# A change to a kernel

A Trainium2 kernel in Tile. Each change is traced through the code before it is run; then its result is given, and at the end why.

## The inputs

From the reference program:

~~~python
kernel_name = 'mk_macaron_d4_jaxref_r8_46a4c3'
~~~

The reference program's inputs, by name, type and shape:

~~~text
L0_attn_x: float32 [2, 1024, 128]
L0_attn_log_A: float32 [128]
L0_attn_B_w: float32 [128, 128]
L0_attn_B_b: float32 [128]
L0_attn_C_w: float32 [128, 128]
L0_attn_C_b: float32 [128]
L0_ffn_cn_w1: float32 [128, 128]
L0_ffn_cn_b1: float32 [128]
L0_ffn_cn_w2: float32 [128, 64]
L0_ffn_cn_b2: float32 [64]
L0_ffn_cn_w3: float32 [64, 32]
L0_ffn_cn_b3: float32 [32]
L0_ffn_cn_w4: float32 [32, 1]
L0_ffn_cn_b4: float32 [1]
L0_ffn_gc_w1: float32 [128, 64]
L0_ffn_gc_b1: float32 [64]
L0_ffn_gc_w2: float32 [64, 32]
L0_ffn_gc_b2: float32 [32]
L0_ffn_gc_w3: float32 [32, 1]
L0_ffn_gc_b3: float32 [1]
L0_ffn_adaptive_range: float32 [1]
L1_attn_Wq: float32 [128, 128]
L1_attn_bq: float32 [128]
L1_attn_Wk: float32 [128, 128]
L1_attn_bk: float32 [128]
L1_attn_Wv: float32 [128, 128]
L1_attn_bv: float32 [128]
L1_attn_Wo: float32 [128, 128]
L1_attn_bo: float32 [128]
L1_ffn_router_w: float32 [128, 8]
L1_ffn_up_w: float32 [7, 128, 512]
L1_ffn_gate_w: float32 [7, 128, 512]
L1_ffn_down_w: float32 [7, 512, 128]
L1_ffn_shared_up_w: float32 [128, 512]
L1_ffn_shared_gate_w: float32 [128, 512]
L1_ffn_shared_down_w: float32 [512, 128]
L2_attn_norm_w: float32 [128]
L2_attn_norm_b: float32 [128]
L2_attn_qkv_w: float32 [384, 128]
L2_attn_qkv_b: float32 [384]
L2_attn_proj_w: float32 [128, 128]
L2_attn_proj_b: float32 [128]
L2_ffn_w1_w: float32 [512, 128]
L2_ffn_w1_s: float32 [512]
L2_ffn_w2_w: float32 [512, 128]
L2_ffn_w2_s: float32 [512]
L2_ffn_h1_w: float32 [512, 512]
L2_ffn_h1_s: float32 [512]
L2_ffn_h2_w: float32 [512, 512]
L2_ffn_h2_s: float32 [512]
L2_ffn_w3_w: float32 [128, 512]
L2_ffn_w3_s: float32 [128]
L3_attn_norm1_w: float32 [128]
L3_attn_norm2_w: float32 [128]
L3_attn_g_wq: float32 [128, 128]
L3_attn_g_kv_down: float32 [128, 32]
L3_attn_g_k_up: float32 [32, 32]
L3_attn_g_v_up: float32 [32, 32]
L3_attn_g_wo: float32 [128, 128]
L3_attn_l_wq: float32 [128, 128]
L3_attn_l_wk: float32 [128, 32]
L3_attn_l_wv: float32 [128, 32]
L3_attn_l_wo: float32 [128, 128]
L3_ffn_Wg: float32 [128, 32]
L3_ffn_W1: float32 [32, 128, 64]
L3_ffn_W2: float32 [32, 64, 128]
L3_ffn_W3: float32 [32, 128, 64]
L3_ffn_Ws1: float32 [128, 128]
L3_ffn_Ws2: float32 [128, 128]
L3_ffn_Ws3: float32 [128, 128]
~~~

## The kernel

This version passes the check below. Parts that the changes do not touch are left out, as marked.

~~~python
from contextlib import ExitStack
import numpy as np
import concourse.bass as bass
import concourse.tile as tile
from concourse import bass_utils, mybir
from concourse.bass import ds, ts
F32 = mybir.dt.float32
F32R = mybir.dt.float32r
BF16 = mybir.dt.bfloat16
I32 = mybir.dt.int32
AF = mybir.ActivationFunctionType
ALU = mybir.AluOpType
# ... lines 13 to 15 left out
T = 2048
NT = 16
D = 128
CH = 4
LN_EPS = 1e-5
NB = 22
# ... lines 22 to 27 stand in the diff
    def add(self, name, a):
        a = np.asarray(a)
        if a.ndim == 1:
            a = a[:, None]
        self.at[name] = (self.n, a.shape[0], a.shape[1])
        self.parts.append(a)
        self.n += a.shape[1]
    def array(self):
        out = np.zeros((128, self.n), np.float32)
        for (o, r, c), a in zip(self.at.values(), self.parts):
            out[:r, o : o + c] = a
        return out
def rep(v, rows=128):
    return np.ascontiguousarray(np.broadcast_to(np.asarray(v).reshape(1, -1), (rows, np.asarray(v).size)))
def host_layout(i):
# ... lines 43 to 74 left out
    packs["pa"] = a
# ... lines 76 to 105 left out
    e.add("nb", f["L2_attn_norm_b"])
    e.add("wqk", f["L2_attn_qkv_w"][:256].T)
    e.add("bqk", rep(f["L2_attn_qkv_b"][:256]))
# ... lines 109 to 133 left out
    n.add("go", f["L3_attn_g_wo"])
    n.add("lqkv", np.concatenate([f["L3_attn_l_wq"][:, hq], f["L3_attn_l_wk"][:, hk], f["L3_attn_l_wv"]], axis=1))
    n.add("lo", f["L3_attn_l_wo"])
    for key, base in (("grope", 1000000.0), ("lrope", 10000.0)):
# ... lines 138 to 141 left out
        n.add(key, cs.reshape(8, 128, 16).transpose(1, 0, 2).reshape(128, 128))
# ... lines 143 to 147 left out
    def hid(w):
# ... lines 149 to 153 left out
    extra = {"ident": np.eye(128, dtype=np.float32), "l1up": cols(up), "l1gate": cols(gate), "l1down": hid(down)}
    extra["l2w"] = np.concatenate(
        [f["L2_ffn_w1_w"].T, f["L2_ffn_w2_w"].T]
        + [hid(np.ascontiguousarray(f[f"L2_ffn_{n}_w"].T)) for n in ("h1", "h2", "w3")],
        axis=1,
    )
    def pairs(w):
        return w.reshape(16, 2, 128, 64).transpose(2, 0, 3, 1).reshape(128, 2048)
    w1, w3 = pairs(f["L3_ffn_W1"]), pairs(f["L3_ffn_W3"])
    w2 = f["L3_ffn_W2"].reshape(16, 2, 64, 128).transpose(2, 1, 0, 3).reshape(128, 2048)
    parts = [w[:, 512 * g : 512 * g + 512] for g in range(4) for w in (w1, w3, w2)]
    extra["l3w"] = np.concatenate(parts + [f["L3_ffn_Ws1"], f["L3_ffn_Ws3"], f["L3_ffn_Ws2"]], axis=1)
    arrays = {n: p.array() for n, p in packs.items()}
# ... lines 167 to 172 stand in the diff
        self.const = self.pool("const", 1)
        self.st = self.pool("st", 4)
        self.lnp = self.pool("lnp", 1)
        self.uid = 0
        self.pool_copy = False
        self.side = self.l1cx = self.l2cx = self.l3cx = self.nacx = self.hl = self.akcx = None
        self.work, self.rest = "left", "right"
    def mark(self, label):
        pass
    def tp(self, name, bufs, **k):
        if k.get("space") is not DRAM:
# ... lines 184 to 187 left out
    def psum(self, shape=(128, 512), dt=F32, tag="ps", bufs=None):
        self.uid += 1
        bufs = self.ps_bufs if bufs is None else bufs
        return self.ps.tile(list(shape), dt, name=f"{tag}_{self.uid}", tag=tag, bufs=bufs)
    def t(self, pool, tag, shape, dt=F32, bufs=None):
        self.uid += 1
        k = {} if bufs is None else {"bufs": bufs}
        return pool.tile(list(shape), dt, name=f"{tag}_{self.uid}", tag=tag, **k)
    def load_pack(self, pool, name, engines=None):
# ... lines 197 to 199 left out
        def get(key):
            o, r, c = self.at[name][key]
            return tl[:r, o : o + c]
        return get
    def setup(self):
        nc = self.nc
        self.X = self.const.tile([128, NT, D], F32, name="X")
        xv = self.ins["x"].rearrange("(t p) d -> p t d", p=128)
        for c in range(CH):
            nc.scalar.dma_start(self.X[:, 4 * c : 4 * c + 4, :], xv[:, 4 * c : 4 * c + 4, :])
        self.ident = self.const.tile([128, 128], F32, name="ident")
        nc.sync.dma_start(self.ident, self.ins["ident"])
    def finish(self):
        ov = self.out.rearrange("(t p) d -> p t d", p=128)
        for c in range(CH):
            self.nc.sync.dma_start(ov[:, 4 * c : 4 * c + 4, :], self.X[:, 4 * c : 4 * c + 4, :])
    def rsqrt_steps(self, v, n, eps, mul=1.0):
        V = self.nc.vector
# ... lines 218 to 240 left out
    def all(self, steps):
        while True:
            try:
                next(steps)
# ... lines 245 to 248 left out
    def ln_steps(self, x, n, out):
        V = self.nc.vector
        st = self.t(self.st, "ln_st", [128, n, 6])
        mv = self.t(self.st, "ln_mv", [128, n, 2])
        for i in range(n):
            yield "V", 202, 0
            V.bn_stats(st[:, i, :], x[:, i, :])
        for i in range(n):
            yield "V", 75, 0
            V.bn_aggr(mv[:, i, :], st[:, i, :])
        r = yield from self.rsqrt_steps(mv[:, :, 1], n, LN_EPS)
        for i in range(n):
            yield "V", 256, 0
            V.tensor_scalar(out[:, i, :], x[:, i, :], mv[:, i, 0:1], r[:, i : i + 1], ALU.subtract, ALU.mult)
    def ln_tok(self, *a):
        self.all(self.ln_steps(*a))
    def timed(self, *streams, spare=()):
        free, now = {}, 0
        live = [[0, next(s, self), s, 0] for s in streams] + [[0, ("P", 0), s, 0] for s in spare]
        while True:
# ... lines 269 to 274 left out
            live = [r for r in live if r[1] is not self]
            if all(r[2] in spare for r in live):
                return
            at, _, i = min((max(r[0], free.get(r[1][0], 0)), r[3], i) for i, r in enumerate(live) if r[1] is not None)
            r = live[i]
            eng, took = r[1][:2]
# ... lines 281 to 290 left out
    def ln_T(self, c):
        y = self.t(self.lnp, "ln_y", [128, 4, D])
        self.ln_tok(self.X[:, 4 * c : 4 * c + 4, :], 4, y)
        return self.transposes(y, 4)
    def l0_prep(self, c):
        nc = self.nc
        A = self.A = self.load_pack(c, "pa")
# ... lines 298 to 305 left out
        sg = c.tile([128, 1], F32, name="l0_sg")
# ... lines 307 to 313 left out
    def l0_turned(self, P, b, k, engine="A", sums=None):
        c = 2 * b + k
        ln = self.t(P, f"ln{c}", [128, 4, D])
# ... lines 317 to 321 left out
        self.nc.scalar.activation(y, p, AF.Copy, accum_out=sums)
        return y
    def l0_ffn(self, P, b, k, sh):
        nc, A = self.nc, self.A
        mm = nc.tensor.matmul
        V, S = nc.vector, nc.scalar
# ... lines 328 to 335 left out
        for cyc in range(3):
            sw = tile("S", [128, 512])
# ... lines 338 to 345 left out
            if cyc == 0 and k == 1:
# ... lines 347 to 354 left out
                g1 = self.t(self.st, "l0_g1", [64, 1])
# ... lines 356 to 396 left out
            base = tile("ln", [128, 4, D]).rearrange("p t d -> p (t d)")
# ... lines 398 to 406 left out
        xs = self.X[:, 4 * c : 4 * c + 4, :].rearrange("p n f -> p (n f)")
        yield "V", 600
        V.scalar_tensor_tensor(xs, p, 0.5, xs, ALU.mult, ALU.add)
    def l0_attn(self, P, b, k, sh):
        nc, A = self.nc, self.A
        mm = nc.tensor.matmul
        c = 2 * b + k
        y = yield from self.l0_turned(P, b, k)
        xs = self.X[:, 4 * c : 4 * c + 4, :]
# ... lines 416 to 432 left out
        xs = xs.rearrange("p n f -> p (n f)")
        yield "V", 600
        nc.vector.tensor_tensor(xs, xs, q, ALU.add)
    def l0(self):
# ... lines 437 to 441 left out
        with self.tp("l0w", 1) as W, self.tp("l0", 1) as P:
# ... lines 443 to 452 left out
            def loads():
                for _ in pre:
                    yield "D", 5000
            E = mybir.EngineType
            with self.tc.manual_schedule(engines={E.PE, E.Activation, E.DVE}):
                self.timed(loads(), *(chunk(b, k) for b in range(2) for k in range(2)))
    def tick(self):
        if self.side is not None and next(self.side, self) is self:
            self.side = None
    def rush(self):
        while self.side is not None:
            self.tick()
# ... lines 465 to 468 left out
    def split(self, hi, lo, src, hi_eng, lo_eng):
        if hi_eng is self.nc.scalar:
            hi_eng.copy(hi, src)
        else:
            hi_eng.tensor_copy(hi, src)
        lo_eng.tensor_tensor(lo, src, hi.bitcast(F32), ALU.subtract)
    def mm3(self, out, wh, wl, xh, xl, start=True, stop=True):
        mm = self.nc.tensor.matmul
        mm(out, wh, xh, start=start, stop=False)
        mm(out, wh, xl, start=False, stop=False)
        mm(out, wl, xh, start=False, stop=stop)
# ... lines 480 to 482 left out
        P = self.l1cx.enter_context(self.tp("l1w", 1, side=side))
# ... lines 484 to 509 left out
        P = self.l1cx.enter_context(self.tp("l1w2", 1, side=side))
# ... lines 511 to 521 left out
    def l1_heads(self, side, keep=2):
        P = self.l1hP = self.l1cx.enter_context(self.tp("l1h", 1, side=side))
        self.lgs = P.tile([128, NT, 8], F32, name="lgs")
        self.hl, self.l1keep = {}, keep
    def l1_head(self, c, tiles=None):
        nc, P = self.nc, self.l1hP
        y, yt = tiles or (self.t(P, "y", [128, 4, D], bufs=1), self.t(P, "yt", [128, 512], bufs=1))
# ... lines 529 to 534 left out
        Q = P if c < self.l1keep else self.l1aP
        yh = Q.tile([128, 512], F32R, name=f"yh{c}")
        yl = Q.tile([128, 512], F32R, name=f"yl{c}")
# ... lines 538 to 547 left out
        self.hl[c] = yh, yl
    def l1_ffn(self, then=None):
        nc = self.nc
        mm = nc.tensor.matmul
        V = nc.vector
# ... lines 553 to 561 left out
        with ExitStack() as cx:
# ... lines 563 to 613 left out
                nb = P1.tile([128, 8], F32, name="nb")
                yield "V", 200
                V.tensor_reduce(nb, cmp, AX.X, ALU.add)
                end = P1.tile([128, 8], F32, name="end")
# ... lines 618 to 688 left out
                src = P1.tile([128, NB], I32, name="src")
# ... lines 690 to 697 left out
                be = P1.tile([1, NB, 7], F32, name="be")
# ... lines 699 to 783 left out
            def turn(j, r, h):
                hp = self.transposes(h, 4)
                ht = self.t(P, "ht", [128, 512])
                nc.scalar.copy(ht, hp)
                return j, r, ht
# ... lines 789 to 807 left out
            def loads():
                for _ in ups:
                    yield "D", 3000
            heads = [self.l1_head(c) for c in range(CH) if c not in hl]
            self.timed(loads(), *heads, route(), spare=(every,))
            got, hid, ready = [fetch(0), fetch(1)], [], []
# ... lines 814 to 850 left out
        P = self.akcx.enter_context(self.tp("ak", 1, side="right"))
# ... lines 852 to 856 left out
    def l1_attn(self):
        nc = self.nc
        mm = nc.tensor.matmul
        V, S = nc.vector, nc.scalar
        S1, S2, AV, PT, LAG = 3, 3, 1, 9, 116
        self.pool_copy = False
        with ExitStack() as cx:
# ... lines 864 to 879 left out
            sg = P1.tile([128, 8, 2, 4, 32], F32, name="stg")
# ... lines 881 to 887 left out
            def qkv(b):
                qk = self.t(P, "qk", [128, 8, 256])
                qks[b] = qk
                vp = vps[b]
                for c in range(2):
                    yp = self.ln_T(2 * b + c)
# ... lines 894 to 922 left out
            def prep(u, parts=1):
                b, g = u // 4, u % 4
                kp = kpads[u % 2]
                src = qks[b].rearrange("p t (w h d) -> p t w h d", w=2, d=8)[:, :, :, 4 * g : 4 * g + 4, :]
# ... lines 927 to 979 left out
            def pass2(u):
# ... lines 981 to 984 left out
                for a in range(2):
                    av = self.psum(tag="av", bufs=AV)
                    end = 512 * a + 512
# ... lines 988 to 1035 left out
            first = (n for u in range(8) for n in pass1(u))
# ... lines 1037 to 1039 left out
            ahead, last, done = (v for it in (q0, p0) for v in it), 0, 0
            while at2 < 8 * 144:
                if at1 < 8 * 144 and at1 - at2 < (30 if at2 < 40 else LAG):
                    u, at = at1 // 144, at1 % 144
                    if at1 == 40 or (at == 0 and u):
                        self.weave(ahead)
                        ahead, last, done = (prep(u + 1) if u < 7 else iter(())), at1, 0
# ... lines 1047 to 1050 left out
                    elif at1 - last >= (10 if done < 6 else 6) and (done < 6 or at > LAG + 8):
                        last = at1
# ... lines 1053 to 1071 left out
        V = self.nc.vector
# ... lines 1073 to 1084 left out
    def proj_tok(self, P, o, t0, w, bias=None, X=None):
# ... lines 1086 to 1088 left out
        nc.scalar.copy(oT, p)
        xs = (self.X if X is None else X)[:, t0 : t0 + 4, :]
        if bias is not None:
            nc.gpsimd.tensor_tensor(xs, xs, bias.unsqueeze(1).to_broadcast([128, 4, 128]), ALU.add)
# ... lines 1093 to 1095 left out
        xf = xs.rearrange("p n f -> p (n f)")
        nc.vector.tensor_tensor(xf, xf, q, ALU.add)
    def feat_out(self, P, yT, c, X=None):
        p = self.transposes(yT.rearrange("p (n f) -> p n f", f=128), 4)
        xs = (self.X if X is None else X)[:, 4 * c : 4 * c + 4, :].rearrange("p n f -> p (n f)")
        self.nc.vector.tensor_tensor(xs, xs, p, ALU.add)
    def l2_first(self, side):
        nc = self.nc
        self.l2cx = ExitStack()
        P = self.l2cx.enter_context(self.tp("l2w", 1, side=side))
        self.H = self.load_pack(P, "ph")
        self.E = self.load_pack(P, "pe")
        s3 = P.tile([128, 1], F32, name="l2s3")
        nc.gpsimd.tensor_scalar(s3, self.H("w3s"), 0.5, None, ALU.mult)
        self.l2s3 = s3
        self.w2 = P.tile([128, 5632], F32R, name="l2W")
        self.ne2 = P.tile([128, 11], F32, name="l2ne")
        self.lossy = P.tile([1, 1], I32, name="l2lossy")
        def steps():
            for i in range(11):
# ... lines 1116 to 1118 left out
                nc.scalar.copy(h, t)
                nc.vector.tensor_tensor(t, t, h.bitcast(F32), ALU.not_equal)
                nc.vector.tensor_reduce(self.ne2[:, i : i + 1], t, AX.X, ALU.max)
                yield
            m = P.tile([128, 1], F32, name="l2m")
            nc.vector.tensor_reduce(m, self.ne2, AX.X, ALU.max)
            p = self.psum()
            nc.tensor.transpose(p[0:1, 0:128], m, self.ident)
            n = P.tile([1, 1], F32, name="l2n")
            nc.vector.tensor_reduce(n, p[0:1, 0:128], AX.X, ALU.max)
            nc.vector.tensor_copy(self.lossy, n)
            yield
        return steps()
    def l2(self):
# ... lines 1133 to 1138 left out
        lossy = nc.values_load(
            self.lossy[0:1, 0:1], min_val=0, max_val=1, skip_runtime_bounds_check_because="the maximum of zeros and ones"
        )
        with self.tc.If(lossy == 0) as cmp:
# ... lines 1143 to 1147 left out
    def l2_arm(self, lossy):
        nc = self.nc
        V, S = nc.vector, nc.scalar
        H = self.H
        with ExitStack() as cx:
            WH, WL = self.w2, None
            if lossy:
                PW = cx.enter_context(self.tp("l2w2", 1, side="right"))
                WL = PW.tile([128, 5632], F32R, name="l2WL")
                for o in range(0, 5632, 512):
                    w = slice(o, o + 512)
                    t = self.t(PW, "t", [128, 512], bufs=2)
                    nc.sync.dma_start(t, self.ins["l2w"][:, w])
# ... lines 1161 to 1251 stand in the diff
        mm = nc.tensor.matmul
        def ps():
            return self.psum(tag="pa", bufs=2)
        hT = self.t(P, "hT", [128, 1024], bufs=1)
        sp = self.psum(tag="sp", bufs=1)
        for c in range(2):
# ... lines 1258 to 1317 stand in the diff
        P = self.l3P = self.l3cx.enter_context(self.tp("l3w", 1, side=side))
        self.M = self.load_pack(P, "pm")
        ltf = P.tile([128, 128], F32, name="ltf")
        nc.gpsimd.memset(ltf, 1.0)
        nc.gpsimd.affine_select(
# ... lines 1323 to 1331 left out
        self.gD = [dp.tile([32, 512], F32, name=f"gates{c}") for c in range(CH)]
        self.routed, self.w3 = {}, {}
# ... lines 1334 to 1337 left out
    def l3_steps(self, P, g):
        nc = self.nc
        H, L, n = self.w3[g]
        for o in range(0, 3 * n, 512):
            w = min(512, 3 * n - o)
            t = self.t(P, "ld", [128, 512], bufs=3)
            nc.sync.dma_start(t[:, :w], self.ins["l3w"][:, 1536 * g + o : 1536 * g + o + w])
            lo = nc.vector if o // 512 % 2 else nc.gpsimd
            self.split(H[:, o : o + w], L[:, o : o + w], t[:, :w], nc.scalar, lo)
            yield
    def l3_room(self, c):
        self.routed[c] = [self.t(self.l3P, f"y{x}", [128, 512], F32R, bufs=2) for x in "hl"]
    def l3_route(self, c, ps, P=None):
        nc, M, P = self.nc, self.M, P or self.l3P
        V, S = nc.vector, nc.scalar
# ... lines 1353 to 1367 stand in the diff
        l3 = lg[:, 0:128].rearrange("p (t e) -> p t e", e=32)
        def sm(tag, shape=(128, 4, 32), dt=F32):
            return self.t(P, tag, list(shape), dt, bufs=1)
# ... lines 1371 to 1420 stand in the diff
    def l3_ffn(self, then=iter(())):
        nc = self.nc
        V, S = nc.vector, nc.scalar
        mm = nc.tensor.matmul
        if not self.l3cx:
            self.l3_first("left")
            self.weave(self.l3_steps(self.l3P, 0))
        with ExitStack() as cx:
            PW = cx.enter_context(self.tp("l3w2", 1, side="left"))
            P = cx.enter_context(self.tp("l3b", 2, side="right"))
            for g in range(1, 5):
                self.l3_room3(PW, g)
            self.side = (v for g in range(1, 5) for v in self.l3_steps(PW, g))
            def weights(e, k):
                H, L, n = self.w3[e // 4]
                w = slice(n * k + 128 * (e % 4), n * k + 128 * (e % 4) + 128)
                return H[:, w], L[:, w]
            acc = {}
            gates = {}
            def gate(n):
                c, e = divmod(n, 17)
                if c < CH and e < 16:
# ... lines 1443 to 1445 left out
            def hidden(c, e):
                yh, yl = self.routed[c]
                h1 = self.psum(tag="h13", bufs=4)
                self.mm3(h1, *weights(e, 0), yh, yl)
                h3 = self.psum(tag="h13", bufs=4)
                self.mm3(h3, *weights(e, 1), yh, yl)
                sg = self.t(P, "sg", [128, 512], bufs=3)
                S.activation(sg, h1, AF.Silu)
                h = self.t(P, "h", [128, 512], bufs=3)
                if e < 16:
                    V.tensor_tensor(sg, sg, gates.pop(17 * c + e), ALU.mult)
                V.tensor_tensor(h, sg, h3, ALU.mult)
                hh = self.t(P, "hh", [128, 512], F32R, bufs=3)
                hl = self.t(P, "hl", [128, 512], F32R, bufs=3)
                self.split(hh, hl, h, S, nc.gpsimd)
                return c, e, hh, hl
            def result(c, e, hh, hl):
                if e == 0:
                    acc[c] = self.psum(tag="acc", bufs=1)
                self.mm3(acc[c], *weights(e, 2), hh, hl, start=(e == 0), stop=(e == 16))
                if e == 16:
                    yT = self.t(P, "yT", [128, 512], bufs=1)
                    S.activation(yT, acc[c], AF.Copy, scale=0.5)
# ... lines 1469 to 1475 stand in the diff
                gate(n)
            lag = []
            for c in range(CH):
                ahead = route(c + 1) if c + 1 < CH and c + 1 not in self.routed else iter(())
                for e in range(17):
                    lag.append(hidden(c, e))
                    gate(17 * c + e + GATES - 1)
                    if len(lag) > 2:
                        result(*lag.pop(0))
                    if e > 2:
                        next(ahead, None)
                    if e % 3 and 17 * c + e > 20:
                        next(then, None)
                    self.tick()
                for _ in ahead:
# ... lines 1491 to 1493 left out
            for _ in then:
# ... lines 1495 to 1497 left out
    def l3_attn_first(self, side):
        nc = self.nc
        V = nc.vector
        self.nacx = ExitStack()
        P = self.naP = self.nacx.enter_context(self.tp("na0", 1, side=side))
        N = self.N = self.load_pack(P, "pn")
        self.sg = P.tile([128, 4, 5, 4, 32], F32, name="sg")
        nc.gpsimd.memset(self.sg, 0.0)
        self.nb = [self.l3_batch(P, 0)]
# ... lines 1507 to 1514 left out
    def l3_batch(self, P, b):
        nc = self.nc
        R = P.tile([128, 8, D], F32, name=f"R{b}")
# ... lines 1518 to 1523 left out
    def l3_heads(self, n, b):
        nc, N, P, sg = self.nc, self.N, self.naP, self.sg
        V, S = nc.vector, nc.scalar
        mm = nc.tensor.matmul
        rope = N("lrope" if n else "grope").rearrange("p (t w d) -> p t w d", t=8, w=2)
        R, kp, vp, qs = self.nb[b]
        def tile(tag, shape):
            return self.t(P, tag, shape, bufs=1)
        for c in range(2):
            r4 = R[:, 4 * c : 4 * c + 4, :]
            if n == 0:
                self.ln_tok(self.X[:, 8 * b + 4 * c : 8 * b + 4 * c + 4, :], 4, r4)
# ... lines 1536 to 1546 left out
            a = tile("a", [128, 4, D])
            V.tensor_tensor(a, r4, rs.unsqueeze(2).to_broadcast([128, 4, D]), ALU.mult)
            yield
            yp = self.transposes(a, 4)
            y = tile("y", [128, 512])
            S.copy(y, yp)
            qk = tile("qk", [128, 4, 160])
            yield
            for i in range(4):
# ... lines 1556 to 1558 left out
                S.copy(vp[:, ti, 0:36].rearrange("p (h d) -> p h d", d=9)[:, :, 0:8], p[:, 160:192].rearrange("p (h d) -> p h d", d=8))
# ... lines 1560 to 1600 left out
    def l3_attn(self):
        nc = self.nc
        V, S = nc.vector, nc.scalar
        mm = nc.tensor.matmul
# ... lines 1605 to 1608 left out
        N = self.N
        with ExitStack() as cx:
# ... lines 1611 to 1626 left out
            def out(n, b, g, av, a):
                ot = ots[n, b]
                self.attn_half(P, av, ot[:, 4 * a : 4 * a + 4], g, V if n == 0 else S)
                if g == 3:
                    R = self.nb[b][0]
                    self.proj_tok(P, ot[:, 4 * a : 4 * a + 4, :], 4 * a, N("lo" if n else "go"), X=R)
                    if n:
                        t0 = 8 * b + 4 * a
                        xs = self.X[:, t0 : t0 + 4, :]
# ... lines 1636 to 1639 left out
            def whole(b, g):
                if g == 0:
                    ots[0, b] = self.t(P, "ot", [128, 8, 128])
                _, kp, _, qs = self.nb[b]
                for a in range(2):
                    av = self.psum(tag="av", bufs=AV)
                    end = 512 * a + 512
                    for kc in range(4 * a + 3, -1, -1):
                        n = min(end - 128 * kc, 512)
                        w = max(n, 256)
                        pts = []
                        for j in range(4):
                            p = self.psum(tag="s2", bufs=S2)
                            mm(p[:, 0:w], kp[:, g, 128 * kc : 128 * kc + 128], qs[:, j, end - w : end], start=True, stop=True)
                            pt = self.t(P, "pt", [128, 512], bufs=10)
                            S.activation(pt[:, 0:n], p[:, w - n : w], AF.Exp, scale=sc)
# ... lines 1656 to 1665 left out
                            pts.append(pt)
# ... lines 1667 to 1669 left out
                        owed.append(
# ... lines 1671 to 1674 left out
                    owed.append(lambda av=av, a=a: out(0, b, g, av, a))
            def near(b, g):
                if g == 0:
                    ots[1, b] = self.t(P, "ot", [128, 8, 128])
                _, kp, _, qs = self.nb[b]
                avs = {}
                for kc in range(7, -1, -1):
# ... lines 1682 to 1687 left out
                    for jj in range(2):
# ... lines 1689 to 1698 left out
                        S.activation(half, p.rearrange("p (w q) -> p w q", w=2)[:, :, o : o + n], AF.Exp, scale=sc)
# ... lines 1700 to 1706 left out
                    for a in (1, 0):
                        lo, hi = max(q0, 512 * a), min(512 * a + 512, q0 + n)
                        if lo < hi:
                            owed.append(
# ... lines 1711 to 1714 left out
                        if kc == 3 * a:
                            owed.append(lambda av=avs[a], a=a: out(1, b, g, av, a))
            def beside(main, it, every):
                for k, _ in enumerate(main):
                    if k % every == every - 1:
                        next(it, None)
                    self.tick()
                for _ in it:
                    pass
            S2, AV, KEEP = 4, 2, 2
            beside((v for g in range(4) for v in whole(0, g)), self.l3_heads(0, 1), 7)
            settle()
            beside((v for g in range(4) for v in whole(1, g)), self.l3_heads(1, 0), 7)
            settle()
            beside((v for g in range(4) for v in near(0, g)), self.l3_heads(1, 1), 2)
# ... lines 1730 to 1736 stand in the diff
        self.nacx.close()
        self.nacx = None
STAGES = ["l0", "l1_ffn", "l1_attn", "l1_ffn2", "l2", "l3_ffn1", "l3_attn", "l3_ffn"]
def build(tc, ins, out, at, stages=None):
    with ExitStack() as ctx:
        net = Net(tc, ctx, ins, out, at)
        net.setup()
        for s in STAGES if stages is None else stages:
            with net.tp("ps", 1, space=PSUM) as net.ps:
                net.ps_bufs = {"l1_attn": 1, "l2": 5, "l3_ffn": 3, "l3_ffn1": 3, "l3_attn": 2}.get(s, 8)
# ... lines 1747 to 1751 left out
def kernel(**inputs):
    import concourse.bacc as bacc
    from concourse.bass_utils import run_bass_kernel_spmd
    arrays, at = host_layout(inputs)
# ... lines 1756 to 1761 left out
    out = nc.dram_tensor("out_0_dram", (T, D), F32, kind="ExternalOutput").ap()
    with tile.TileContext(nc) as tc:
        build(tc, ins, out, at)
    r = run_bass_kernel_spmd(nc, [feeds], core_ids=[0])
    return r.results[0]["out_0_dram"].reshape(np.asarray(inputs["L0_attn_x"]).shape)
~~~

## The check

Each version is built for the chip and then run in the instruction-level simulator with its race detector on. The run must end, and the outputs must be finite and agree with the reference within bounds. A version can fail by a data race, a semaphore race, a deadlock, NaN or inf, wrong values, a read of memory that it has not written, or a refusal by the build. The simulator fills memory that was never written with NaN and refuses most reads of bytes that still belong to an earlier tile. Tile gives a tile its slot at its first write; tiles of one tag take their slots in the order in which the code first writes them, while other ready work may be reordered; a deadlock over slots is found when the kernel is built.

## Change 1, to the kernel above

~~~diff
--- before.py
+++ after.py
@@ -22,6 +22,7 @@
 LATENCY = 127
 START = 7700, 7700, 11700, 13700
 GATES = 4
+PAIRS = 14
 class Pack:
     def __init__(self):
         self.at, self.parts, self.n = {}, [], 0
@@ -167,6 +168,76 @@
     arrays.update(extra)
     arrays["x"] = f["L0_attn_x"].reshape(T, D)
     return arrays, {n: p.at for n, p in packs.items()}
+class Step:
+    def __init__(self, prio, after, eng=None, ns=0, fn=None, gen=None, take=(), give=()):
+        self.prio, self.after = prio, [a for a in after if a is not None]
+        self.eng, self.ns, self.fn, self.gen, self.take, self.give = eng, ns, fn, gen, take, give
+        self.at = self.end = None
+class Plan:
+    def __init__(self):
+        self.steps, self.prio = [], 0
+    def ring(self, size):
+        return {"size": size, "taken": []}
+    def buffer(self, ring):
+        return {"ring": ring, "readers": 0, "free": None}
+    def add(self, eng, ns, fn, after=(), take=(), give=(), prio=None):
+        for g in give:
+            g["readers"] += 1
+        self.steps.append(Step(self.prio if prio is None else prio, after, eng, ns, fn, None, take, give))
+        return self.steps[-1]
+    def chain(self, gen, after=(), prio=None):
+        self.steps.append(Step(self.prio if prio is None else prio, after, gen=gen))
+        return self.steps[-1]
+    def ready(self, s):
+        if s.at is None:
+            if any(a.end is None for a in s.after):
+                return None
+            s.at = max((a.end + LATENCY for a in s.after), default=0)
+            if s.gen:
+                self.go(s)
+        t = s.at
+        for g in s.take:
+            size, taken = g["ring"]["size"], g["ring"]["taken"]
+            if len(taken) >= size:
+                old = taken[len(taken) - size]["free"]
+                if old is None:
+                    return None
+                t = max(t, old)
+        return t
+    def go(self, s):
+        for n in s.gen:
+            if n is not None:
+                s.eng, s.ns = n[:2]
+                return
+        s.end = s.at
+    def run(self):
+        free = {}
+        while self.steps:
+            best = None
+            for s in self.steps:
+                t = self.ready(s)
+                if t is not None:
+                    key = max(t, free.get(s.eng, 0)), s.prio
+                    if best is None or key < best[0]:
+                        best = key, s
+            assert best is not None, "no step can be taken"
+            (t, _), s = best
+            if s.end is None:
+                end = free[s.eng] = t + s.ns
+                for g in s.take:
+                    g["ring"]["taken"].append(g)
+                if s.gen:
+                    s.at = end + LATENCY
+                    self.go(s)
+                else:
+                    s.fn()
+                    s.end = end
+                for g in s.give:
+                    g["readers"] -= 1
+                    if not g["readers"]:
+                        g["free"] = end
+            if s.end is not None:
+                self.steps.remove(s)
 class Net:
     def __init__(self, tc, ctx, ins, out, at):
         self.tc, self.nc, self.ctx, self.ins, self.out, self.at = tc, tc.nc, ctx, ins, out, at
@@ -1161,91 +1232,141 @@
                     nc.gpsimd.tensor_tensor(WL[:, w], t, WH[:, w].bitcast(F32), ALU.subtract)
             P = cx.enter_context(self.tp("l2b", 2 - lossy, side="left"))
             PA = cx.enter_context(self.tp("l2c", 2 - lossy, side="left"))
-            self.side = self.l3_steps(self.l3P, 0)
-            def hl(src):
-                h = self.t(P, "hh", [128, 512], F32R, bufs=10 - lossy)
-                l = self.t(P, "hl", [128, 512], F32R, bufs=10 - lossy)
-                self.split(h, l, src, V, V)
-                return h, l
-            def part(o, xs, off, stride, ks, n):
-                mm = nc.tensor.matmul
-                for k in ks:
-                    w = slice(off + k * stride, off + k * stride + 128)
-                    xh, xl = xs[k]
-                    mm(o, WH[:, w], xh, start=(k == 0), stop=False)
+            plan = Plan()
+            banks = plan.ring(self.ps_bufs)
+            pairs, fs, sgs = plan.ring(PAIRS - 5 * lossy), plan.ring(3), plan.ring(3)
+            mm = nc.tensor.matmul
+            def bank():
+                return plan.buffer(banks)
+            def take(g):
+                g["tile"] = self.psum()
+                return g["tile"]
+            def pair():
+                return plan.buffer(pairs)
+            def take_pair(g):
+                h, l = (self.t(P, f"h{x}", [128, 512], F32R, bufs=PAIRS - 5 * lossy) for x in "hl")
+                g["tile"] = h, l
+                return h
+            part_ns = 640 if lossy else 427
+            def part(g, x, w, first, last, after, **k):
+                def fn():
+                    o = take(g) if first else g["tile"]
+                    xh, xl = x["tile"]
+                    mm(o, WH[:, w], xh, start=first, stop=False)
                     if lossy:
                         mm(o, WL[:, w], xh, start=False, stop=False)
-                    mm(o, WH[:, w], xl, start=False, stop=(k == n - 1))
-            hid = {}
-            def first(m):
-                yp = self.ln_T(m % CH)
-                y = self.t(P, "y", [128, 512])
-                S.copy(y, yp)
-                xs = [hl(y)]
-                hid[m] = []
+                    mm(o, WH[:, w], xl, start=False, stop=last)
+                return plan.add("P", part_ns, fn, after, take=[g] if first else [], give=[x], **k)
+            def cut(x, f, src, after, give):
+                def fn():
+                    h, l = x["tile"]
+                    V.tensor_tensor(l, src(), h.bitcast(F32), ALU.subtract)
+                return plan.add("V", 600, fn, after, give=give)
+            def col(w):
+                return slice(w, w + 128)
+            def first(m, after):
+                c, ln = m % CH, [None]
+                def norm():
+                    ln[0] = self.t(self.lnp, "ln_y", [128, 4, D])
+                    yield from self.ln_steps(self.X[:, 4 * c : 4 * c + 4, :], 4, ln[0])
+                n = plan.chain(norm(), after)
+                g, x = bank(), pair()
+                def turn():
+                    p = take(g)
+                    for i in range(4):
+                        nc.tensor.transpose(p[:, 128 * i : 128 * i + 128], ln[0][:, i, :], self.ident)
+                n = plan.add("P", 430, turn, [n], take=[g])
+                n = plan.add("A", 570, lambda: S.copy(take_pair(x), g["tile"]), [n], take=[x])
+                n = cut(x, None, lambda: g["tile"], [n], [g])
+                out = []
                 for o in range(4):
-                    g = self.psum()
-                    part(g, xs, 128 * o, 0, (0,), 1)
-                    u = self.psum()
-                    part(u, xs, 512 + 128 * o, 0, (0,), 1)
-                    sg = self.t(P, "sg", [128, 512])
-                    S.activation(sg, g, AF.Silu, scale=H("w1s")[:, o : o + 1])
-                    f = self.t(P, "f", [128, 512], bufs=3)
-                    V.scalar_tensor_tensor(f, u, H("w2s")[:, o : o + 1], sg, ALU.mult, ALU.mult)
-                    hid[m].append(hl(f))
-                    yield
-            def middle(m, nm, off):
-                hs, ns = hid[m], []
-                def end(g, o):
-                    f = self.t(P, "f", [128, 512], bufs=3)
-                    S.activation(f, g, AF.Gelu, scale=H(nm)[:, o : o + 1])
-                    ns.append(hl(f))
-                g0, g1 = self.psum(), self.psum()
-                for o, g in enumerate((g0, g1)):
-                    part(g, hs, off + 128 * o, 512, range(3), 4)
-                    yield
-                for o, g in enumerate((g0, g1)):
-                    part(g, hs, off + 128 * o, 512, (3,), 4)
-                    end(g, o)
-                for o in (2, 3):
-                    g = self.psum()
-                    part(g, hs, off + 128 * o, 512, range(4), 4)
-                    end(g, o)
-                    yield
-                hid[m] = ns
-            def last(m):
-                g = self.psum()
-                part(g, hid[m], 5120, 128, range(4), 4)
-                yo = self.t(P, "yo", [128, 512])
-                S.activation(yo, g, AF.Copy, scale=self.l2s3)
-                yield
-                self.feat_out(P, yo, m % CH)
-                yield
-            def ffns():
-                yield from first(0)
-                for m in range(2 * CH):
-                    yield from middle(m, "h1s", 1024)
-                    yield from middle(m, "h2s", 3072)
-                    if m + 1 < 2 * CH:
-                        yield from first(m + 1)
-                    yield from last(m)
+                    plan.prio += 1
+                    a, b = bank(), bank()
+                    na = part(a, x, col(128 * o), True, True, [n])
+                    nb = part(b, x, col(512 + 128 * o), True, True, [n])
+                    sg, f, y = plan.buffer(sgs), plan.buffer(fs), pair()
+                    def silu(sg=sg, a=a, o=o):
+                        sg["tile"] = self.t(P, "sg", [128, 512], bufs=3)
+                        S.activation(sg["tile"], a["tile"], AF.Tanh, scale=s1[:, o : o + 1])
+                    def gated(sg=sg, a=a):
+                        V.scalar_tensor_tensor(sg["tile"], sg["tile"], 1.0, a["tile"], ALU.add, ALU.mult)
+                    def product(sg=sg, b=b, f=f, o=o):
+                        f["tile"] = self.t(P, "f", [128, 512], bufs=3)
+                        V.scalar_tensor_tensor(f["tile"], b["tile"], s12[:, o : o + 1], sg["tile"], ALU.mult, ALU.mult)
+                    na = plan.add("A", 570, silu, [na], take=[sg])
+                    na = plan.add("V", 660, gated, [na], give=[a])
+                    na = plan.add("V", 660, product, [na, nb], take=[f], give=[b, sg])
+                    na = plan.add("A", 570, lambda y=y, f=f: S.copy(take_pair(y), f["tile"]), [na], take=[y])
+                    out.append((y, cut(y, f, lambda f=f: f["tile"], [na], [f])))
+                return out
+            def middle(hs, nm, off):
+                out = []
+                for o in range(4):
+                    plan.prio += 1
+                    g, n = bank(), None
+                    for k, (x, after) in enumerate(hs):
+                        n = part(g, x, col(off + 128 * o + 512 * k), k == 0, k == 3, [n, after])
+                    f, y = plan.buffer(fs), pair()
+                    def gelu(y=y, g=g, o=o):
+                        S.activation(take_pair(y), g["tile"], AF.Gelu, scale=H(nm)[:, o : o + 1])
+                    def again(f=f, g=g, o=o):
+                        f["tile"] = self.t(P, "f", [128, 512], bufs=3)
+                        S.activation(f["tile"], g["tile"], AF.Gelu, scale=H(nm)[:, o : o + 1])
+                    a = plan.add("A", 570, gelu, [n], take=[y], give=[g])
+                    a = plan.add("A", 570, again, [n, a], take=[f], give=[g])
+                    out.append((y, cut(y, f, lambda f=f: f["tile"], [a], [f])))
+                return out
+            def last(m, hs):
+                g, q, n = bank(), bank(), None
+                plan.prio += 1
+                for k, (x, after) in enumerate(hs):
+                    n = part(g, x, col(5120 + 128 * k), k == 0, k == 3, [n, after])
+                yo = [None]
+                def scaled():
+                    yo[0] = self.t(P, "yo", [128, 512])
+                    S.activation(yo[0], g["tile"], AF.Copy, scale=self.l2s3)
+                def turn():
+                    p = take(q)
+                    for i in range(4):
+                        nc.tensor.transpose(p[:, 128 * i : 128 * i + 128], yo[0][:, 128 * i : 128 * i + 128], self.ident)
+                def add():
+                    c = m % CH
+                    xs = self.X[:, 4 * c : 4 * c + 4, :].rearrange("p n f -> p (n f)")
+                    V.tensor_tensor(xs, xs, q["tile"], ALU.add)
+                n = plan.add("A", 570, scaled, [n], give=[g])
+                n = plan.add("P", 430, turn, [n], take=[q])
+                return plan.add("V", 600, add, [n], give=[q])
+            s1 = self.t(P, "s1", [128, 4])
+            V.tensor_scalar(s1, H("w1s"), 0.5, None, ALU.mult)
+            s12 = self.t(P, "s12", [128, 4])
+            V.tensor_tensor(s12, s1, H("w2s"), ALU.mult)
             def pa():
                 return self.psum(tag="pa", bufs=2)
-            others = {
-                32: self.l2_attn(PA, 0),
-                60: self.l2_attn(PA, 1),
-                74: self.l3_route(0, pa, PA),
-                90: self.l3_route(1, pa, PA),
-            }
-            live = []
-            for n, _ in enumerate(ffns()):
-                if n in others:
-                    live.append(others[n])
-                while live and next(live[0], self) is self:
-                    live.pop(0)
-                self.tick()
-            assert not live
-            self.rush()
+            def loads():
+                for _ in self.l3_steps(self.l3P, 0):
+                    yield "A", 570
+            plan.chain(loads(), prio=1000)
+            ended, attn, route, hs = {}, {}, None, {}
+            for m in range(2 * CH):
+                for k in (m, m + 1):
+                    if k in hs or k == 2 * CH:
+                        continue
+                    plan.prio = 100 * m + (25 if k > m else 0)
+                    hs[k] = first(k, [attn[k // 2 - 2] if k >= CH else None])
+                plan.prio = 100 * m + 20
+                x = middle(hs[m], "h1s", 1024)
+                plan.prio += 10
+                x = middle(x, "h2s", 3072)
+                plan.prio += 10
+                n = last(m, x)
+                if m < CH and m % 2:
+                    attn[m // 2] = plan.chain(self.l2_attn(PA, m // 2), [n, prev], prio=100 * m + 250)
+                if CH <= m < CH + 2:
+                    route = plan.chain(self.l3_route(m - CH, pa, PA), [n, route], prio=100 * m + 350)
+                prev = n
+            E = mybir.EngineType
+            with self.tc.manual_schedule(engines={E.PE, E.Activation, E.DVE}):
+                plan.run()
     def l2_attn(self, P, b):
         nc, E = self.nc, self.E
         V, S = nc.vector, nc.scalar
@@ -1258,60 +1379,72 @@
             t0 = 8 * b + 4 * c
             xs = self.X[:, t0 : t0 + 4, :]
             u = self.t(P, "u", [128, 4, D])
-            self.ln_tok(xs, 4, u)
-            yield
+            yield from self.ln_steps(xs, 4, u)
             w = self.t(P, "w", [128, 4, D])
-            self.ln_tok(u, 4, w)
+            yield from self.ln_steps(u, 4, w)
             nc.gpsimd.tensor_tensor(xs, xs, u, ALU.add)
-            yield
+            yield "P", 430
             p = ps()
             for i in range(4):
                 nc.tensor.transpose(p[:, i * 128 : i * 128 + 128], w[:, i, :], self.ident)
+            yield "V", 600
             V.tensor_scalar(hT[:, 512 * c : 512 * c + 512], p, E("nw"), E("nb"), ALU.mult, ALU.add)
-            yield
-            for i in range(4):
-                p = ps()
-                mm(p[:, 0:256], hT[:, 512 * c + 128 * i : 512 * c + 128 * i + 128], E("wqk"), start=True, stop=True)
-                qk = self.t(P, "qk", [128, 256], bufs=3)
-                V.tensor_tensor(qk, p[:, 0:256], E("bqk"), ALU.add)
-                if i % 2:
-                    yield
-                n = 4 * c + i
-                mm(sp[:, 0:128], qk[:, 0:128], qk[:, 128:256], start=(n == 0), stop=(n == 7))
-        yield
+            qk = {}
+            for i in range(5):
+                if i < 4:
+                    yield "P", 427, 0
+                    p = ps()
+                    mm(p[:, 0:256], hT[:, 512 * c + 128 * i : 512 * c + 128 * i + 128], E("wqk"), start=True, stop=True)
+                if i > 0:
+                    yield "P", 214, 0
+                    n = 4 * c + i - 1
+                    mm(sp[:, 0:128], qk[i - 1][:, 0:128], qk[i - 1][:, 128:256], start=(n == 0), stop=(n == 7))
+                if i < 4:
+                    yield "V", 330
+                    qk[i] = self.t(P, "qk", [128, 256], bufs=3)
+                    V.tensor_tensor(qk[i], p[:, 0:256], E("bqk"), ALU.add)
         mx = self.t(self.st, "l2mx", [128, 1])
+        yield "V", 200
         V.tensor_reduce(mx, sp[:, 0:128], AX.X, ALU.max)
         nm = self.t(self.st, "l2nm", [128, 1])
+        yield "V", 75
         V.tensor_scalar(nm, mx, -1.0 / 32, None, ALU.mult)
         ex = self.t(P, "ex", [128, 128])
         sm = self.t(self.st, "l2sm", [128, 1])
+        yield "A", 250
         S.activation(ex, sp[:, 0:128], AF.Exp, bias=nm, scale=1.0 / 32, accum_out=sm)
+        yield "V", 75
         V.reciprocal(sm, sm)
+        yield "V", 200
         V.tensor_scalar(ex, ex, sm, None, ALU.mult)
-        yield
+        yield "P", 214
         p = ps()
         mm(p[:, 0:128], ex, E("wp"), start=True, stop=True)
         G = self.t(P, "G", [128, 128])
+        yield "V", 200
         V.tensor_copy(G, p[:, 0:128])
-        yield
+        yield "P", 214
         p = ps()
         mm(p[:, 0:128], E("wv"), G, start=True, stop=True)
         W = self.t(P, "W", [128, 128])
+        yield "V", 200
         V.tensor_copy(W, p[:, 0:128])
+        yield "P", 214
         p = ps()
         mm(p[:, 0:128], E("bv"), G, start=True, stop=True)
         bb = self.t(P, "bb", [128, 128])
+        yield "V", 200
         V.tensor_tensor(bb, p[:, 0:128], E("bp"), ALU.add)
-        yield
         for c in range(2):
             xs = self.X[:, 8 * b + 4 * c : 8 * b + 4 * c + 4, :]
             nc.gpsimd.tensor_tensor(xs, xs, bb.unsqueeze(1).to_broadcast([128, 4, 128]), ALU.add)
+            yield "P", 860
             q = ps()
             for i in range(4):
                 mm(q[:, 128 * i : 128 * i + 128], hT[:, 512 * c + 128 * i : 512 * c + 128 * i + 128], W, start=True, stop=True)
             xf = xs.rearrange("p n f -> p (n f)")
+            yield "V", 600
             V.tensor_tensor(xf, xf, q, ALU.add)
-            yield
     def l3_first(self, side):
         nc = self.nc
         self.l3cx = ExitStack()
@@ -1353,15 +1486,22 @@
         mm = nc.tensor.matmul
         cnt = self.cnt
         yt = self.t(P, "yt", [128, 4, D], bufs=1)
-        self.ln_tok(self.X[:, 4 * c : 4 * c + 4, :], 4, yt)
-        yield
+        yield from self.ln_steps(self.X[:, 4 * c : 4 * c + 4, :], 4, yt)
+        yield None
+        yield "P", 430
         p = ps()
         for i in range(4):
             nc.tensor.transpose(p[:, i * 128 : i * 128 + 128], yt[:, i, :], self.ident)
+        yield "A", 570
         y = self.t(P, "y", [128, 512], bufs=1)
         S.copy(y, p)
-        self.split(*self.routed[c], y, V, V)
-        yield
+        yield "V", 330
+        yh, yl = self.routed[c]
+        V.tensor_copy(yh, y)
+        yield "V", 600
+        V.tensor_tensor(yl, y, yh.bitcast(F32), ALU.subtract)
+        yield None
+        yield "P", 220
         lg = ps()
         for i in range(4):
             mm(lg[:, 32 * i : 32 * i + 32], y[:, 128 * i : 128 * i + 128], M("wg"), start=True, stop=True)
@@ -1371,50 +1511,70 @@
         def bc(a):
             return a.unsqueeze(2).to_broadcast([128, 4, 32])
         mx = sm("mx", (128, 4))
+        yield "V", 200
         V.tensor_reduce(mx, l3, AX.X, ALU.max)
         pr = sm("pr")
+        yield "V", 200
         V.tensor_tensor(pr, l3, bc(mx), ALU.subtract)
+        yield "A", 250
         S.activation(pr, pr, AF.Exp)
-        yield
+        yield None
         sums = sm("sums", (128, 4))
+        yield "V", 200
         V.tensor_reduce(sums, pr, AX.X, ALU.add)
+        yield "V", 75
         V.reciprocal(sums, sums)
+        yield "V", 200
         V.tensor_tensor(pr, pr, bc(sums), ALU.mult)
         top = sm("top", (128, 4, 8))
+        yield "V", 400
         for i in range(4):
             V.max(top[:, i, :], pr[:, i, :])
-        yield
+        yield None
         gt, eq, inc = sm("gt"), sm("eq"), sm("inc")
         v4 = top[:, :, 3:4].to_broadcast([128, 4, 32])
+        yield "V", 200
         V.tensor_tensor(gt, pr, v4, ALU.is_gt)
+        yield "V", 200
         V.tensor_tensor(eq, pr, v4, ALU.is_equal)
         cg = sm("cg", (128, 4))
+        yield "V", 200
         V.tensor_reduce(cg, gt, AX.X, ALU.add)
+        yield "V", 330
         V.tensor_tensor_scan(
             inc.rearrange("p t e -> p (t e)"), M("seg"), eq.rearrange("p t e -> p (t e)"), 0.0, ALU.mult, ALU.add
         )
-        yield
+        yield None
+        yield "V", 200
         V.tensor_tensor(inc, inc, bc(cg), ALU.add)
+        yield "V", 200
         V.scalar_tensor_tensor(eq, inc, 4.0, eq, ALU.is_le, ALU.mult)
         mk = sm("mk", dt=BF16)
+        yield "V", 200
         V.tensor_tensor(mk, gt, eq, ALU.add)
+        yield "V", 400
         for i in range(4):
             n = 4 * c + i
             V.tensor_tensor(cnt[:, n + 1, :], cnt[:, n, :], mk[:, i, :], ALU.add)
-        yield
+        yield None
+        yield "P", 110
         rk = ps()
         mm(rk[:, 0:128], self.lt3, mk.rearrange("p t e -> p (t e)"), start=True, stop=False)
         mm(rk[:, 0:128], self.on3, cnt[:, 4 * c : 4 * c + 4, :].rearrange("p t e -> p (t e)"), start=False, stop=True)
+        yield "V", 200
         V.tensor_tensor(pr, pr, mk, ALU.mult)
+        yield "V", 200
         V.scalar_tensor_tensor(pr, rk[:, 0:128].rearrange("p (t e) -> p t e", e=32), 1024.0, pr, ALU.is_lt, ALU.mult)
-        yield
+        yield None
+        yield "P", 430
         wp = ps()
         for i in range(4):
             nc.tensor.transpose(wp[:32, 128 * i : 128 * i + 128], pr[:, i, :], self.ident)
         wT = self.t(P, "wT", [32, 512], bufs=1)
+        yield "V", 330
         V.tensor_copy(wT, wp[:32, :])
         nc.sync.dma_start(self.gD[c], wT)
-        yield
+        yield None
     def l3_ffn1(self):
         self.l3_attn_first("right")
         self.l3_ffn(self.l3_heads(0, 0))
@@ -1469,7 +1629,7 @@
                     self.feat_out(P, yT, c)
             def route(c):
                 self.l3_room(c)
-                return self.l3_route(c, self.psum)
+                return (v for v in self.l3_route(c, self.psum) if v is None)
             if 0 not in self.routed:
                 self.weave(route(0))
             for n in range(GATES - 1):
@@ -1730,7 +1890,7 @@
             settle()
             for c in range(2):
                 self.l3_room(c)
-            routes = (v for c in range(2) for v in self.l3_route(c, self.psum))
+            routes = (v for c in range(2) for v in self.l3_route(c, self.psum) if v is None)
             beside((v for g in range(4) for v in near(1, g)), routes, 3)
             settle()
             self.rush()
~~~

### Trace

1. The diff, hunk by hunk.
   - `PAIRS = 14` sets the bufs of tags "hh" and "hl".
   - `Step` and `Plan` are a list scheduler in simulated time. Rings count PSUM banks, pairs, "f" and "sg". A chain is a generator stepped one yield at a time.
   - `l2_arm`: `first`, `middle` and `last` become plan steps. Silu becomes Tanh with `s1` and `s12`. The whole plan runs under `manual_schedule` for PE, Activation and DVE.
   - `l2_attn` gains engine yields and calls `ln_steps`. The score matmul trails the qk matmul by one.
   - `l3_route` gains engine yields, with `None` as coarse marks.
   - The two other callers of `l3_route` keep only `v is None`.

2. Arithmetic of the new Silu. Tanh receives scale `s1` = 0.5·w1s, so `sg` = tanh(z/2) with z = a·w1s. `gated` gives (sg+1)·a, and `product` multiplies by b and by `s12` = 0.5·w1s·w2s. The product is b·w2s·z·(1+tanh(z/2))/2, which equals silu(z)·b·w2s. Each `scalar_tensor_tensor` has one PSUM tensor (`a` or `b`), and its scalar is the constant 1.0 (`gated`) or lies in SBUF (`product`). The Trainium skill allows one PSUM tensor input on VectorE, so these operands are legal.

3. Weight columns. `middle` uses `off + 128*o + 512*k`, and the old code used `off + 128*o` with stride 512. `last` uses 5120 + 128k, as before. start falls at k = 0 and stop at k = 3, and `n` chains the four parts in order. Each group owns a whole bank, so interleaved groups cannot clear each other's bits.

4. Dependencies between passes. `first(4)` is built at m = 3 and waits on `attn[0]`, made at m = 1. `first(6)` is built at m = 5 and waits on `attn[1]`, made at m = 3. `prev` is assigned at the end of m = 0, before its first use at m = 1. The routes follow `last(4)` and `last(5)`. Every key exists when it is used.

5. Bank ring. Tag "ps" has 5 banks, "pa" 2 and "sp" 1, which makes 8. Buffer number n is taken only when number n−5 has a `free` time, and `free` is set once the last giver has been emitted. In `middle`, `gelu` and `again` both give `g`, so the count is 2 and the bank is freed after both reads. In `first`, the copy of `g` is not counted, but `cut` gives `g` and comes after that copy. The bank ring is sound.

6. Pair ring. `x` is given by 8 parts in `first`, 4 in `middle` and 1 in `last`. At most 14 pairs are live. `hl` receives its first write in `cut`, perhaps in another order than `hh`, yet no more than 14 are live at once. "f" and "sg" have rings of 3 and bufs=3. Late binding is covered: loop lambdas carry `y=y, f=f, sg=sg`, and the free names in `first` are not rebound.

7. Which tiles have no ring? `yo`, `ln_y` and the tiles inside chains. `yo` is written once per m, far apart, with the transposes soon after. `ln_y` comes from `self.lnp`, made by `self.pool("lnp", 1)`, and `self.t(self.lnp, "ln_y", [128, 4, D])` passes no bufs. One slot therefore serves all eight `first` calls. The question is whether two norms can overlap.

8. When norms start. For k < CH, `first(k, [None])` runs `plan.chain(norm(), after)`, and `Step` filters out `None`, leaving an empty `after`. `ready` then sets `s.at = 0` and calls `go`, so at the first scan norms 0, 1, 2 and 3 are all ready at time 0. Their priorities are 0, 25, 125 and 225. No edge ties norm(1) to the transposes `turn` of chunk 0.

9. Do they interleave? `ln_steps` yields triples such as `"V", 202, 0`, but `go` keeps only `n[:2]`, and `run` sets `s.at = end + LATENCY`, LATENCY being 127.
   - t = 0: norm(0) issues bn_stats and ends at 202. Its next step is ready at 329.
   - t = 202: norm(1) has key (202, 25) against norm(0)'s 329, so norm(1) issues and ends at 404.
   - t = 404: norm(0) and norm(2) tie on time, and priority 0 wins. It ends at 606, with its next step at 733.
   - t = 606: norm(1), ready at 531, issues again.
   
   norm(1) therefore trails norm(0) by about one step.

10. Through the short steps. After a 75 ns step of norm(0), norm(1) fills the gap, and then norm(2) may take one. Norms 0 and 1 then resume in priority order. The body of `rsqrt_steps` is left out, but both norms run the same one and are offset by about one step, so the trail does not grow by several steps.

11. The final writes. norm(0) writes `out[:, 0, :]` for 256 ns at some T. Its write i=1 is ready only at T + 383, while DVE is free at T + 256, where norm(1) is ready. In the steady pattern the DVE order is norm(0) i=0, norm(1)'s last rsqrt step, norm(0) i=1, norm(1) i=0, norm(0) i=2, norm(1) i=1, norm(0) i=3. The first write of chunk 1's `ln_y` precedes writes i=2 and i=3 of chunk 0's.

12. What that write needs. With one slot, the second `ln_y` gets its place only when the first is released, after its last reader. That reader is `turn` of chunk 0 on PE, whose transpose i=3 reads `ln[0][:, 3, :]`, written by norm(0) i=3. That instruction stands behind norm(1) i=0 on DVE. Could the scheduler swap them? DVE is in the `manual_schedule` engines, so its order is the emitted one. The Trainium skill also describes VectorE's queue as strict FIFO. The cycle is norm(1) i=0 → slot release → transposes → norm(0) i=3 → norm(1) i=0.

13. Remaining places. The old `ffns` emitted a whole `ln_T`, transposes included, before the next norm, so one slot was enough. Both arms of the `If` are built, and both run the same plan. The filtered `l3_route` callers still execute all code between `None` yields. In `l2_attn`, `qk` has 3 slots and each is read one iteration later, which fits.

14. Weighing. Arithmetic, column indices, banks and pairs hold. The single `ln_y` slot, shared by norms whose DVE steps alternate, forms a wait cycle that depends on no run-time timing and should be found while the kernel is built. The one uncertainty is the omitted `rsqrt_steps`, and it runs alike in both norms. The forecast is a deadlock over slots.

Verdict before the run: it deadlocks (chance of passing: 8 in 100).

### Result

The version deadlocked.

~~~text
DeadlockException: Deadlock detected!
Tile ln_y_2609_9306 (needed by I-9382, InstTensorScalarPtr from kernel.py::333) is waiting for a slot of tag 'ln_y' of pool 'lnp' (bufs=1); all of that tag's slots are held by ln_y_2606_9303.
If the tiles on a line above must be live at the same time, raise bufs= for their tag or give some of them another tag.
  line 1923, in kernel: with tile.TileContext(nc) as tc:
~~~

## Trying a fix

Steps 7 to 12 found this: `ln_y_2609_9306` waits behind `ln_y_2606_9303` for the one slot of 'ln_y'. A norm must follow the previous `turn`; that needs no second buffer. The same slip leaves `attn[1]` unordered after `attn[0]`, though both share the single `hT`.

~~~diff
--- before.py
+++ after.py
@@ -1249,4 +1249,5 @@
                 return h
             part_ns = 640 if lossy else 427
+            turned = []
             def part(g, x, w, first, last, after, **k):
                 def fn():
@@ -1270,5 +1271,5 @@
                     ln[0] = self.t(self.lnp, "ln_y", [128, 4, D])
                     yield from self.ln_steps(self.X[:, 4 * c : 4 * c + 4, :], 4, ln[0])
-                n = plan.chain(norm(), after)
+                n = plan.chain(norm(), after + turned)
                 g, x = bank(), pair()
                 def turn():
@@ -1277,4 +1278,5 @@
                         nc.tensor.transpose(p[:, 128 * i : 128 * i + 128], ln[0][:, i, :], self.ident)
                 n = plan.add("P", 430, turn, [n], take=[g])
+                turned[:] = [n]
                 n = plan.add("A", 570, lambda: S.copy(take_pair(x), g["tile"]), [n], take=[x])
                 n = cut(x, None, lambda: g["tile"], [n], [g])
@@ -1361,5 +1363,5 @@
                 n = last(m, x)
                 if m < CH and m % 2:
-                    attn[m // 2] = plan.chain(self.l2_attn(PA, m // 2), [n, prev], prio=100 * m + 250)
+                    attn[m // 2] = plan.chain(self.l2_attn(PA, m // 2), [n, prev, attn.get(0)], prio=100 * m + 250)
                 if CH <= m < CH + 2:
                     route = plan.chain(self.l3_route(m - CH, pa, PA), [n, route], prio=100 * m + 350)
~~~

Each norm is now emitted after the four transposes that read the previous `ln_y`, so its first write waits only on earlier instructions. The second edge does the same for `hT`. No space is added. The new edges shift every later step of the plan, so the FIFO rings of 5 banks, 3 "f" and 14 or 9 pairs may run dry and raise "no step can be taken", and the 9 pairs of the lossy arm are the tightest. Left-out lines could hide another shared tile. Chance of passing: 68 in 100.

The patched version passed the check.

The run confirms that ordering the norms cures the fault; the patched version was not run on a chip. "A norm must follow the previous `turn`" is too strong: only its `out` writes need that. The statistics, held back too, give up overlap between norms. Whether the `attn.get(0)` edge was needed is unproven, since no run tested it alone. "shift every later step of the plan" is also unproven: the edges bind only their successors.

## Why change 1 failed

The deciding rule is Tile's: a tile gets its slot at its first write and holds it until its last use, here its last reader. Under `manual_schedule` the DVE order is the emitted one, so a first write that finds every slot of its tag held, and is emitted there ahead of DVE work which every holder's last reader needs, can never proceed. Before change 1, `ln_T` emitted each norm together with its transposes, so the reader always came ahead of the next first write.

On a chip. The build stops while the instructions are being ordered, so no program exists and nothing reaches a chip.

The trace in hindsight. The forecast was right, and by the real cause. Steps 7, 8 and 12 decided it: one slot, no edge from a `turn` to the next norm, and a fixed DVE order. Step 10 and the exact DVE order in step 11 rested on the left-out body of `rsqrt_steps`; the deadlock shows that two norms overlapped harmfully, not that exact order.

Step 7's dismissal of `yo` as "far apart", and step 13's slot count for `qk`, which looked at one chain alone, were guesses that the failing run did not test. The patched version passed without touching `yo`. Step 6 names 14 pairs, but the lossy arm has `PAIRS - 5 * lossy`, which is 9; the passing build covers that ring in both arms.

The trace also did not ask whether the two attention chains can overlap on the tags of `PA` and on "pa" and "sp", or a route and the second attention chain on "pa"; none of these has a ring. The patched version orders the two attention chains but leaves a route free beside the second one, and it passed. Whether the chains would have collided without their edge is not shown.

To carry over. When whole calls are broken into steps that a planner interleaves in a fixed engine order, check for every tag that its slots are modelled, that they suffice for all its tiles that can be live at once, or that an edge makes the next first write follow the last use of the tile it replaces.
